# A change to a kernel

A Trainium2 kernel in raw Bass. Each change is traced through the code before it is run; then its result is given, and at the end why.

## The inputs

The reference program's inputs, by name, type and shape:

~~~text
L0_attn_video: float32 [8, 512, 128]
L0_attn_Wq: float32 [128, 128]
L0_attn_bq: float32 [128]
L0_attn_Wk: float32 [128, 128]
L0_attn_bk: float32 [128]
L0_attn_Wv: float32 [128, 128]
L0_attn_bv: float32 [128]
L0_attn_Wo: float32 [128, 128]
L0_attn_bo: float32 [128]
L0_attn_proj: float32 [32, 8]
L0_attn_W1: float32 [512, 128]
L0_attn_b1: float32 [512]
L0_attn_W2: float32 [128, 512]
L0_attn_b2: float32 [128]
L0_attn_g2: float32 [128]
L0_attn_be2: float32 [128]
L0_attn_g3: float32 [128]
L0_attn_be3: float32 [128]
L0_ffn_gate_W: float32 [8, 128]
L0_ffn_gate_b: float32 [8]
L0_ffn_wi_W: float32 [512, 128]
L0_ffn_wi_b: float32 [512]
L0_ffn_wo_W: float32 [128, 512]
L0_ffn_wo_b: float32 [128]
L0_ffn_lora_A: float32 [8, 4, 128]
L0_ffn_lora_B: float32 [8, 512, 4]
L0_c: float32 [8, 128]
L0_wmod: float32 [128, 768]
L1_attn_wq: float32 [128, 1024]
L1_attn_wk: float32 [128, 1024]
L1_attn_wv: float32 [128, 1024]
L1_attn_wo: float32 [1024, 128]
L1_attn_W1: float32 [16, 64, 64]
L1_attn_b1: float32 [16, 1, 64]
L1_attn_theta: float32 [16, 64, 1]
L1_attn_theta_bias: float32 [16, 1, 1]
L1_attn_alpha: float32 [64]
L1_attn_gamma: float32 [16, 1, 64]
L1_attn_beta: float32 [16, 1, 64]
L1_ffn_W_r: float32 [128, 128]
L1_ffn_W_k: float32 [128, 128]
L1_ffn_W_v: float32 [128, 128]
L1_ffn_mu_r: float32 [128]
L1_ffn_mu_k: float32 [128]
L1_c: float32 [8, 128]
L1_wmod: float32 [128, 768]
~~~

## The kernel

This version passes the check below. Parts that the changes do not touch are left out, as marked.

~~~python
from contextlib import ExitStack
import numpy as np
import concourse.bass as bass
from concourse import mybir
F32 = mybir.dt.float32
BF16 = mybir.dt.bfloat16
ALU = mybir.AluOpType
ACT = mybir.ActivationFunctionType
AX = mybir.AxisListType.X
B, N, D = 8, 512, 128
PAIRS = B // 2
T = N // 128
H0, DH, M = 16, 8, 32
FEAT = H0 * M
G = FEAT // 128
FF = 512
NF = FF // 128
E, R = 8, 4
GA = E + E * R
H, HD, K = 16, 64, 64
NJ = N // K
HW = H * HD
HP = H // 2
HH = H // 2
HALF = HH * HD
C = HD + 1
EPS_K, LN_EPS, TTT_EPS = 1e-4, 1e-5, 1e-6
NORM = DH ** -0.25
ROOT_HD = 8.0
def views(spec):
    where, at = {}, 0
    for name, width in spec:
        where[name] = (at, width)
        at += width
    return where, at
PACKS = {
# ... lines 37 to 39 left out
    "compose": [("wqT", HP * D), ("wo", HP * D)],
    "attn": [("ident", 128), ("wq", D), ("wk", D), ("wv", D), ("half_square", H0), ("proj", FEAT)],
    "attn2": [("ctx_mask", 128), ("wo0", D), ("w1", FF), ("w2", NF * D)],
    "expert": [("gate_a", GA), ("wi", FF), ("wof", NF * D), ("lora_b", FF), ("first", E)],
# ... lines 44 to 47 left out
def shape_constants():
    head_of_dim = np.arange(D) // DH
    head_of_feat = np.arange(FEAT) // M
    same = (head_of_dim[:, None] == head_of_feat[None, :]).astype(np.float32)
    return {
        "ident": np.eye(128, dtype=np.float32),
        "proj_mask": same * np.float32(NORM),
        "ctx_mask": (np.arange(128)[:, None] % M // DH == np.arange(128)[None, :] // M).astype(np.float32),
        "half_square": (head_of_dim[:, None] == np.arange(H0)[None, :]).astype(np.float32) * np.float32(0.5 * NORM * NORM),
        "first": np.tile(np.arange(E, 0, -1, dtype=np.float32)[None, :], (128, 1)),
        "token_rate": np.tile(1.0 / np.arange(1, K + 1, dtype=np.float32), 2)[:, None].astype(np.float32),
    }
(LN1_STATS, LN1, QKV, Q_SHIFT, K_MAX, STABLE, K_SHIFT, K_FEATURES, CONTEXT, Q_FEATURES, ATTEND, ATTN_T, PROJECT, LN2, FF1, FF2,
 LN3, LN4, GATE, LORA, EXPERT1, EXPERT2, LN5, N_STEPS) = range(24)
(MIX_STATS, MIX_NORM, MIX_SHIFT, MIX_IN, MIX_OUT, N_MIX) = range(6)
SLOTS = 2 * NJ
FIRST_ORDER = "1010111010010110100101100101010111010100001010"
ROUND_ORDER = "rk1k0ls10navqsnzbcql0avzk0kbdlc1aedvz1wleb1wavqkyzcy0lfbcqdfkalevzdwnybeav0zokck01flbdq0qcwaeyvz1dqfblwo11kncayvze10dbqk1lfec1wy0wlyadvz1bf0ea0vkzoqwq1cly0bdckffeaqvzobdlkw10cavzlewbyyd0cavmz0bfdekqkl0fcqeawwvyzy1dofk0lfmq10eaw0vzb0qlcyd1mbo1ewcqya1vz0bcfdn1defwyewy1offm0o1m"
LAST_ORDER = "rkmslmavzbkclsavzkqbdqclkaevlzwydbaevwzkcbkcldqyfaevzmwqdlfbkayvzceoqbfldcwklavymzbecfdkqavzwelbdocqkwayvzlmdqfybaevwzfykceblodfkcwavqydzlbfeawvykqzcqbckledofawyvzqebldfwqceayvkzmbdwqcolfeyawkvdmzybfelwofcayvzqbcdfqemwoydewmyffmommmmm"
PER_TOKEN = {"v": SLOTS, "z": SLOTS, "w": SLOTS, "y": SLOTS, "0": N_STEPS, "1": N_STEPS, "r": 1, "s": 2, "k": SLOTS, "l": SLOTS, "a": SLOTS, "b": SLOTS, "c": SLOTS, "d": SLOTS,
             "q": SLOTS, "e": SLOTS, "f": SLOTS, "o": NJ, "m": 2 * N_MIX}
WARM = {
    "h2T1_0": 14, "umT1_0": 6, "h3T0_0": 4, "h3T1_0": 20, "fq11_0": 12, "o6_3": 8, "o7_3": 8,
}
def turns():
    taken = dict.fromkeys(PER_TOKEN, 0)
    for what in FIRST_ORDER + ROUND_ORDER.replace("n", "") + (PAIRS - 2) * ROUND_ORDER.replace("n", "m") + LAST_ORDER:
        pair, step = divmod(taken[what], PER_TOKEN[what])
        taken[what] += 1
        if pair < PAIRS:
            yield what, pair, step
    assert all(taken[what] >= PAIRS * n for what, n in PER_TOKEN.items()), taken
PER_BATCH = [f"ln{n}_{what}" for n in range(1, 6) for what in ("var", "std", "hat")]
PER_BATCH += ["k_max_ready", "k_stab_ready", "k_shifted", "k_exp", "q_exp", "x_layer0"]
PER_PAIR = [
    "x_moved", "dve_step", "rate_sig", "w_started",
    "w_ready", "z_squared", "z_var", "z_std", "scale_ready", "g_hat", "grad_base", "grad_ready", "k_scaled", "dw_done",
    "zq_squared", "zq_inv", "zq_ready", "att_step", "zq_var", "zq_std", "ln6_var", "ln6_std", "ln6_hat", "mix_ready", "key_ready", "x_ttt", "x_final",
]
def build(nc, a, out):
    with ExitStack() as ctx:
        def sb(name, shape, dtype=F32):
            return ctx.enter_context(nc.sbuf_tensor(name, shape, dtype))
        def new_sem(name):
            return ctx.enter_context(nc.semaphore(name))
        ps = ctx.enter_context(nc.psum_tensor("ps", [128, 8, 512], F32))
        bank = [ps[:, i, :] for i in range(8)]
        tile = {n: sb(f"pack_{n}", [128, views(PACKS[n])[1]]) for n in ("cols", "attn", "attn2", "expert", "ttt", "rows")}
        def part(pack, name):
            at, width = views(PACKS[pack])[0][name]
            return tile[pack][:, at:at + width]
        cT = tile["cols"][:, 0:2 * B].rearrange("p (l b) -> p l b", l=2)
        b_q0, b_k0, g2, be2, mu_r, mu_k, alpha, token_rate, b_1, b_i, betaT, gammaT = (
            part("cols", n) for n in ("bq", "bk", "g2", "be2", "mu_r", "mu_k", "alpha", "token_rate", "b1", "bi", "beta", "gamma"))
        ident, w_q0, w_k0, w_v0, half_square, proj_bd = (part("attn", n) for n in ("ident", "wq", "wk", "wv", "half_square", "proj"))
        w_o0, w_1 = (part("attn2", n) for n in ("wo0", "w1"))
        ctx_mask = part("attn2", "ctx_mask")
        w_2 = part("attn2", "w2").rearrange("p (f d) -> p f d", f=NF)
        w_ga, w_i, lora_b, first = (part("expert", n) for n in ("gate_a", "wi", "lora_b", "first"))
        w_of = part("expert", "wof").rearrange("p (f d) -> p f d", f=NF)
        w_k1, w_q1, w_r, w_kf, w_vf = (part("ttt", n) for n in ("wk1", "wq1", "w_r", "w_kf", "w_vf"))
# ... lines 109 to 127 left out
        L = []
        for u in range(2):
            tiles = sb(f"tiles{u}", [128, 6, N])
            rows_ = sb(f"feats{u}", [128, 4, 512])
            L.append(dict(
# ... lines 133 to 135 left out
                qT=tiles[:, 2, :], q2=tiles[:, 3, :], kT=tiles[:, 4, :], k2=tiles[:, 5, :],
                v=sb(f"v{u}", [128, T, D]), qmax=sb(f"qmax{u}", [128, T, H0]), qd=sb(f"qd{u}", [128, T, H0]), qf=tiles[:, 2:6, :],
                big=rows_, ek=sb(f"ek{u}", [128, T, G, 129]), kmax=sb(f"kmax{u}", [128, T, H0]),
                kmx=sb(f"kmx{u}", [128, H0]), stab=sb(f"stab{u}", [H0, 1]), sd=sb(f"sd{u}", [H0, H0]),
                ctx=sb(f"ctx{u}", [128, G, 36]), y=sb(f"y{u}", [128, T, D]),
                lg=sb(f"lg{u}", [128, T, E]), lm=sb(f"lm{u}", [128, T]), eq=sb(f"eq{u}", [128, T, E]),
                um=sb(f"um{u}", [128, T, E * R]), umT=sb(f"umT{u}", [128, N]),
            ))
            L[u]["rden"] = L[u]["qmax"]
        xc_pair = sb("xc", [128, 2, NJ, D])
        h3_pair = sb("h3", [128, 2, NJ, 2, K])
# ... lines 147 to 188 left out
        s_mean = mix_k[0:C, 0:H]
        names = [f"{n}_{u}" for n in PER_BATCH for u in range(2)] + PER_PAIR
        names += [f"filled_{i}" for i in range(8)] + [f"drained_{i}" for i in range(8)]
        S = {n: new_sem(n) for n in names}
# ... lines 193 to 206 left out
        def loaded(eng, name):
            eng.wait_ge(loaded_sem[name], 16 * len(loads[name]))
        LEVELS = HD.bit_length() - 1
        N_LAYER0_SET = 6
        N_POOL_SET = N_LAYER0_SET + 4 + 10 + 1 + LEVELS + LEVELS + 1 + 1 + 5 + 1 + 2
# ... lines 212 to 215 left out
        def chunk(p, j):
            return h3_pair[:, p % 2, j, :, :].rearrange("p b t -> p (b t)")
        def slot_of(p, s):
            return (p, s, s // 2, s % 2, SLOTS * p + s, slice(HH * (s % 2), HH * (s % 2 + 1)), slice(HALF * (s % 2), HALF * (s % 2 + 1)))
        @block.tensor
        def _(pe):
# ... lines 222 to 224 left out
            def begin(name):
                first = 8 - ring[1]
                b = first + ring[0] % ring[1]
                ring[0] += 1
                if count[b]:
                    pe.wait_ge(S[f"drained_{b}"], count[b])
                count[b] += 1
                for _ in range(WARM.get(name, 0)):
                    mm(bank[b], ident_bf[:, :], ident_bf[:, :].unsqueeze(1).broadcast_to([128, 4, 128]), start=True, stop=True)
                fills[name] = (b, count[b])
                return b
            def end(ins, b):
                ins.then_inc(S[f"filled_{b}"], 1)
            def ready(name):
                b, n = fills[name]
                pe.wait_ge(S[f"drained_{b}"], n)
# ... lines 241 to 248 left out
            for g in range(HP):
                last = mm(bank[1][:, 0:D], betaT[:, g:g + 1].broadcast_to([128, 128]), s_wo[:, g, :], start=(g == 0), stop=(g == HP - 1))
            last.then_inc(pe_set, 1)
            loaded(pe, "attn")
# ... lines 253 to 255 left out
            def transposed_hat(name, p, u, sem):
                b = begin(f"{name}{u}_{p}")
                pe.wait_ge(S[f"{sem}_{u}"], p + 1)
                for t in range(T):
                    last = nc.tensor.transpose(bank[b][:, t * 128:(t + 1) * 128], L[u]["hat"][:, t, :], ident[:, :])
                end(last, b)
            def layer0(p, step, u):
                l = L[u]
                if step == LN1:
                    transposed_hat("hT", p, u, "ln1_hat")
                elif step == QKV:
                    ready(f"hT{u}_{p}")
                    for n, (w, name) in enumerate(((w_q0, "qT"), (w_k0, "kT"))):
                        b = begin(f"{name}{u}_{p}")
                        end(mm(bank[b], w[:, :], l["hT"][:, :], start=True, stop=True), b)
                    b = begin(f"v{u}_{p}")
                    for t in range(T):
                        last = mm(bank[b][:, t * D:(t + 1) * D], l["hT"][:, t * 128:(t + 1) * 128], w_v0[:, :], start=True, stop=True)
                    end(last, b)
                    b = begin(f"gates{u}_{p}")
                    for k in range(2):
                        last = mm(bank[b][:, k * D:(k + 1) * D], mod_all[:, 2 + 3 * k, 2 * p + u:2 * p + u + 1].broadcast_to([128, 128]),
                                  ident, start=True, stop=True)
                    end(last, b)
                elif step in (Q_SHIFT, K_MAX):
                    name, src = ("xq", "qT") if step == Q_SHIFT else ("xk", "kT")
                    ready(f"{src}{u}_{p}")
                    if step == Q_SHIFT:
                        b = begin(f"dq{u}_{p}")
                        for t in range(T):
                            last = mm(bank[b][:, t * H0:(t + 1) * H0], l["q2"][:, t * 128:(t + 1) * 128], half_square[:, :], start=True, stop=True)
                        end(last, b)
                    for t in range(T):
                        b = begin(f"{name}{u}{t}_{p}")
                        end(mm(bank[b], l[src][:, t * 128:(t + 1) * 128], proj_bd[:, :], start=True, stop=True), b)
                elif step == STABLE:
                    b = begin(f"kmT{u}_{p}")
                    pe.wait_ge(S[f"k_max_ready_{u}"], p + 1)
                    end(nc.tensor.transpose(bank[b][0:H0, 0:128], l["kmx"][:, :], ident[:, :]), b)
                elif step == Q_FEATURES:
                    pe.wait_ge(S[f"q_exp_{u}"], T * (p + 1))
                    for g in range(G):
                        b = begin(f"fq{u}{g}_{p}")
                        for t in range(T):
                            last = nc.tensor.transpose(bank[b][:, t * 128:(t + 1) * 128], l["big"][:, t, g * 128:(g + 1) * 128], ident[:, :])
                        end(last, b)
                    b = begin(f"ctxT{u}_{p}")
                    ready(f"ctx{u}_{p}")
                    for n in range(2):
                        last = nc.tensor.transpose(bank[b][:, n * 128:(n + 1) * 128], l["y"][:, n, :], ident[:, :])
                    end(last, b)
                elif step == K_SHIFT:
                    b = begin(f"kb{u}_{p}")
                    pe.wait_ge(S[f"k_stab_ready_{u}"], p + 1)
                    for t in range(T):
                        o = bank[b][:, t * H0:(t + 1) * H0]
                        mm(o, l["k2"][:, t * 128:(t + 1) * 128], half_square[:, :], start=True, stop=False)
                        last = mm(o, ones[0:H0, :], l["sd"][:, :], start=False, stop=True)
                    end(last, b)
                elif step == CONTEXT:
                    loaded(pe, "attn2")
                    pe.wait_ge(S[f"k_exp_{u}"], T * (p + 1))
                    ready(f"v{u}_{p}")
                    b = begin(f"ctx{u}_{p}")
                    for at, sums in ((0, False), (256, True)):
                        for t in range(T):
                            for g in range(G):
                                rows_g = slice(32 * g, 32 * g + 32)
                                last = mm(bank[b][rows_g, at:at + 129], ones[:, 0:32] if sums else l["v"][:, t, rows_g], l["ek"][:, t, g, :],
                                          start=(t == 0), stop=(t == T - 1))
                    end(last, b)
# ... lines 327 to 359 left out
                elif step == FF2:
# ... lines 361 to 363 left out
                    for t in range(T):
                        o = bank[b][:, t * D:(t + 1) * D]
                        mm(o, l["kT"][:, t * 128:(t + 1) * 128], ident[:, :], start=True, stop=False, is_transpose=True)
                        for f in range(NF):
                            last = mm(o, l["big"][:, f, t * 128:(t + 1) * 128], w_2[:, f, :], start=False, stop=(f == NF - 1))
                    end(last, b)
                elif step == LN4:
# ... lines 371 to 390 left out
                elif step == EXPERT2:
# ... lines 392 to 394 left out
                    for t in range(T):
                        for f in range(NF):
                            last = mm(bank[b][:, t * D:(t + 1) * D], l["big"][:, f, t * 128:(t + 1) * 128], w_of[:, f, :],
                                      start=(f == 0), stop=(f == NF - 1))
                    end(last, b)
                elif step == LN5:
                    transposed_hat("h3T", p, u, "ln5_hat")
            def turned(name, src, wait):
                b = begin(name)
                wait()
                for g in range(4):
                    last = nc.tensor.transpose(bank[b][:, g * 128:(g + 1) * 128], src[:, g * 128:(g + 1) * 128], ident[:, :])
                end(last, b)
            def predict(b, src, f):
                for h in range(HH * f, HH * (f + 1)):
                    for c in range(2):
                        last = mm(bank[b][64 * c:64 * c + 64, (h % HH) * HD:(h % HH + 1) * HD],
                                  src[:, h, 64 * c:64 * c + 64], w_sb[:, f, c, h % HH, :], start=True, stop=True)
                end(last, b)
            def gate_row(b, p, k, n):
                for c in range(2):
                    last = mm(bank[b][64 * c:64 * c + 64, 0:D], mod_all[:, k, 2 * p + c:2 * p + c + 1].broadcast_to([128, 64]), ident,
                              start=True, stop=True)
                end(last, b)
            def start_state(p, f):
                for n in (2 * f, 2 * f + 1):
                    if p:
                        pe.wait_ge(S["w_ready"], (SLOTS + 2) * p - 1 + f)
                    elif count[n]:
                        pe.wait_ge(S[f"drained_{n}"], count[n])
                    for part in range(3):
                        last = mm(bank[n][0:C, :], ident_bf[0:C, 0:C],
                                  w_parts[:, part, HH * f:HH * (f + 1), :].rearrange("c h d -> c (h d)"),
                                  start=(part == 0), stop=(part == 2), skip_group_check=True)
                last.then_inc(S["w_started"], 1)
            def start(p):
                for u in range(2):
                    ready(f"h3T{u}_{p}")
                b = begin(f"rate_{p}")
                for j in range(NJ):
                    last = mm(bank[b][:, j * H:(j + 1) * H], chunk(p, j), w_theta[:, :], start=True, stop=True)
                end(last, b)
                gate_row(begin(f"g_att_{p}"), p, 8, 0)
# ... lines 438 to 473 left out
            def attended(p, j):
                b = begin(f"o{j}_{p}")
                for f in range(2):
                    ready(f"zT_{SLOTS * p + 2 * j + f}")
                mm(bank[b][:, 0:D], chunk(p, j), w_qo[:, :], start=True, stop=False)
                for g in range(HP):
                    last = mm(bank[b][:, 0:D], zT[:, g, :], g_wo[:, g, :], start=False, stop=(g == HP - 1))
                end(last, b)
# ... lines 482 to 523 left out
        def filled(eng, name):
            b, n = fills[name]
            eng.wait_ge(S[f"filled_{b}"], n)
            return bank[b]
        def drained(name):
            return S[f"drained_{fills[name][0]}"]
        def ready(eng, name):
            b, n = fills[name]
            eng.wait_ge(S[f"drained_{b}"], n)
        @block.scalar
        def _(act):
            loaded(act, "mod")
            nc.scalar.activation(s_sig[:, :, :], cT, ACT.Sigmoid).then_inc(act_set, 1)
            act.wait_ge(pe_set, 2)
            nc.scalar.copy(w_qo[:, :], bank[0][:, 0:D])
            nc.scalar.copy(bc_out1[:, :], bank[1][:, 0:D]).then_inc(act_set, 1)
            loaded(act, "attn")
            act.wait_ge(dve_set, 3)
            act.wait_ge(pool_set, N_LAYER0_SET)
            def root(name, src, dst, u=None, scale=1.0, eps=LN_EPS):
                key = name if u is None else f"{name}_{u}"
                nc.scalar.activation(dst, src, ACT.Sqrt, bias=eps, scale=scale).then_inc(S[key], 1)
            def modulated(name, dst, shift, scl_):
                src = filled(act, name)
                nc.scalar.activation(dst, src, ACT.Identity, bias=shift, scale=scl_)\
                   .then_inc(drained(name), 1)
            def layer0(p, step, u):
                l, c = L[u], 2 * p + u
                roots = {LN1_STATS: "ln1", PROJECT: "ln2", FF2: "ln3", LN3: "ln4", EXPERT2: "ln5"}
                if step == LN1:
                    modulated(f"hT{u}_{p}", l["hT"][:, :], mod_all[:, 0, c:c + 1], mod_all[:, 1, c:c + 1])
                elif step == QKV:
                    for name, dst, dst2, bias in (("qT", "qT", "q2", b_q0), ("kT", "kT", "k2", b_k0)):
                        src = filled(act, f"{name}{u}_{p}")
                        nc.scalar.activation(l[dst][:, :], src, ACT.Identity, bias=bias[:, :])
                        nc.scalar.activation(l[dst2][:, :], src, ACT.Square, bias=bias[:, :]).then_inc(drained(f"{name}{u}_{p}"), 1)
                    src = filled(act, f"gates{u}_{p}")
                    nc.scalar.copy(g_ab0[:, u, :, :].rearrange("p k d -> p (k d)"), src[:, 0:2 * D]).then_inc(drained(f"gates{u}_{p}"), 1)
                elif step == K_MAX:
                    for t in range(T):
                        src = filled(act, f"xk{u}{t}_{p}")
                        nc.scalar.copy(l["ek"][:, t, :, 0:128], src.rearrange("p (g f) -> p g f", g=G)).then_inc(drained(f"xk{u}{t}_{p}"), 1)
                elif step == STABLE:
                    for t in range(T):
                        ready(act, f"xq{u}{t}_{p}")
                        nc.scalar.activation(l["big"][:, t, :], l["big"][:, t, :], ACT.Exp).then_inc(S[f"q_exp_{u}"], 1)
                elif step == Q_FEATURES:
                    ready(act, f"kb{u}_{p}")
                    for g in range(G):
                        src = filled(act, f"fq{u}{g}_{p}")
                        nc.scalar.activation(l["qf"][:, g, :], src, ACT.Identity, bias=EPS_K).then_inc(drained(f"fq{u}{g}_{p}"), 1)
                    src = filled(act, f"ctxT{u}_{p}")
                    nc.scalar.copy(l["ctx"][:, :, 0:32], src[:, 0:128].rearrange("p (g d) -> p g d", g=G))
                    nc.scalar.copy(l["ctx"][:, :, 32:36], src[:, 128:256].rearrange("p (g h e) -> p g h e", g=G, e=DH)[:, :, :, 0]).then_inc(drained(f"ctxT{u}_{p}"), 1)
                elif step == K_FEATURES:
                    for t in range(T):
                        act.wait_ge(S[f"k_shifted_{u}"], T * p + t + 1)
                        nc.scalar.activation(l["ek"][:, t, :, 0:128], l["ek"][:, t, :, 0:128], ACT.Exp).then_inc(S[f"k_exp_{u}"], 1)
                elif step == ATTN_T:
                    src = filled(act, f"attnT{u}_{p}")
                    nc.scalar.copy(l["q2"][:, :], src).then_inc(drained(f"attnT{u}_{p}"), 1)
                elif step == LN2:
                    modulated(f"x1T{u}_{p}", l["kT"][:, :], be2[:, :], g2[:, :])
                elif step in (FF1, EXPERT1):
                    name, bias = ("f1", b_1) if step == FF1 else ("f2", b_i)
                    for f in range(NF):
                        src = filled(act, f"{name}{u}{f}_{p}")
                        nc.scalar.activation(l["big"][:, f, :], src, ACT.Relu, bias=bias[:, f:f + 1]).then_inc(drained(f"{name}{u}{f}_{p}"), 1)
                elif step == LN4:
                    modulated(f"h2T{u}_{p}", l["hT"][:, :], mod_all[:, 3, c:c + 1], mod_all[:, 4, c:c + 1])
                elif step == LORA:
                    src = filled(act, f"umT{u}_{p}")
                    nc.scalar.copy(l["umT"][0:E * R, :], src[0:E * R, :]).then_inc(drained(f"umT{u}_{p}"), 1)
                elif step == LN5:
                    if p == 0:
# ... lines 599 to 608 left out
            def state(f):
                nc.scalar.copy(w_sb[:, f, :, :, :].rearrange("p b h d -> p (b h d)"),
                               ps[0:C, 2 * f:2 * f + 2, :].rearrange("p a c -> p (a c)")).then_inc(S["w_ready"], 1)
            def split_heads(key, dst, f):
                src = filled(act, key).rearrange("p (g t) -> p g t", g=4)
                d = dst[0:HD, HH * f:HH * (f + 1), :].rearrange("p (g e) t -> p g e t", e=2)
                nc.scalar.copy(d[:, :, 0, :], src[0:HD])
                nc.scalar.copy(d[:, :, 1, :], src[HD:128]).then_inc(drained(key), 1)
            def start(p):
                ready(act, f"rate_{p}")
                nc.scalar.activation(eta[:, :, :], eta[:, :, :], ACT.Sigmoid).then_inc(S["rate_sig"], 1)
                src = filled(act, f"g_att_{p}")
                if p >= 2:
                    act.wait_ge(S["x_ttt"], NJ * (p - 1))
                nc.scalar.copy(g_att[:, p % 2, :], src[:, 0:D]).then_inc(drained(f"g_att_{p}"), 1)
            def slot(what, p, s):
                p, s, j, f, g, hs, cols = slot_of(p, s)
                if what == "k":
                    src = filled(act, f"k1_{g}")
                    if g >= 2:
                        act.wait_ge(S["k_scaled"], g - 1)
                    nc.scalar.copy(k_tok[:, cols], src).then_inc(drained(f"k1_{g}"), 1)
                elif what == "l":
                    split_heads(f"kT_{g}", kT1, f)
# ... lines 633 to 645 left out
                elif what == "e":
# ... lines 647 to 649 left out
                    nc.scalar.activation(sqq, src, ACT.Square).then_inc(S["zq_squared"], 1)
                    nc.scalar.copy(zq_hat[:, cols], src).then_inc(drained(f"zq_{g}"), 1)
                elif what == "w":
                    act.wait_ge(S["zq_var"], g + 1)
                    nc.scalar.activation(qstd[:, hs], qsum[:, hs], ACT.Sqrt, bias=TTT_EPS, scale=1.0 / HD).then_inc(S["zq_std"], 1)
                elif what == "f":
                    src = filled(act, f"zT_{g}")
                    nc.scalar.copy(zT[:, 4 * f:4 * f + 4, :].rearrange("p g t -> p (g t)"), src).then_inc(drained(f"zT_{g}"), 1)
            def attended(p, j):
                src = filled(act, f"o{j}_{p}")
                if NJ * p + j >= 2:
                    act.wait_ge(S["x_ttt"], NJ * p + j - 1)
                nc.scalar.copy(att1[:, j % 2, :], src[:, 0:D]).then_inc(drained(f"o{j}_{p}"), 1)
            def mixing(p, step):
                half, step = divmod(step, N_MIX)
                n = 2 * p + half
                if step == MIX_STATS:
                    act.wait_ge(S["ln6_var"], n + 1)
                    nc.scalar.activation(std6[:, :], mv6[:, :, 1], ACT.Sqrt, bias=LN_EPS).then_inc(S["ln6_std"], 1)
                    if half == 0:
                        src = filled(act, f"g_mix_{p}")
                        nc.scalar.copy(g_mix[:, :], src[:, 0:D]).then_inc(drained(f"g_mix_{p}"), 1)
                elif step == MIX_NORM:
                    src = filled(act, f"h4_{n}").rearrange("p (j b t) -> p j b t", j=4, b=2)
# ... lines 674 to 699 left out
        def _(dve):
            V = nc.vector
            steps = [0]
            def counted(ins, sem):
                steps[0] += 1
                ins.then_inc(sem, 1)
                return steps[0]
            def link0(ins):
                dve.wait_ge(set_step, counted(ins, set_step))
# ... lines 709 to 711 left out
            link0(V.tensor_tensor(rate[:, :], token_rate, alpha, ALU.add))
            link0(V.tensor_scalar(rate[:, :], rate[:, :], 0.0, -ROOT_HD / HD, ALU.max, ALU.mult))
            V.tensor_scalar(mu_r, mu_r, -1.0, None, ALU.add)
            V.tensor_scalar(mu_k, mu_k, -1.0, None, ALU.add)
# ... lines 716 to 721 left out
            link0(V.tensor_scalar(size, gv, -1.0, None, ALU.mult))
            link0(V.tensor_tensor(size, size, gv, ALU.max))
            link0(V.tensor_scalar(size, size, 0.25, None, ALU.max))
            link0(V.scalar_tensor_tensor(gv, sign, -1.0, size, ALU.add, ALU.mult))
            loaded(dve, "attn")
            V.tensor_tensor(proj_bd, proj_bd, s_mask, ALU.mult).then_inc(dve_set, 2)
            dve.wait_ge(dve_set, 3)
            dve.wait_ge(pool_set, N_LAYER0_SET)
            def go_on(ins):
                return counted(ins, S["dve_step"])
            def settled(n):
                dve.wait_ge(S["dve_step"], n)
            def link(ins):
                settled(go_on(ins))
            def over(ap, n):
                return ap.unsqueeze(1).broadcast_to([128, n, D])
            def norm_stats(name, u, src):
                l = L[u]
                for t in range(T):
                    n = go_on(V.bn_stats(l["stats"][:, t, :], src[:, t, :]))
                settled(n)
                for t in range(T):
                    last = V.bn_aggr(l["mv"][:, t, :], l["stats"][:, t, :])
                last.then_inc(S[f"{name}_var_{u}"], 1)
            def norm_apply(name, p, u, src):
                l = L[u]
                dve.wait_ge(S[f"{name}_std_{u}"], p + 1)
                link(V.reciprocal(l["inv"][:, :], l["std"][:, :]))
                for t in range(T):
                    last = V.tensor_scalar(l["hat"][:, t, :], src[:, t, :], l["mv"][:, t, 0:1], l["inv"][:, t:t + 1],
                                           ALU.subtract, ALU.mult)
                last.then_inc(S[f"{name}_hat_{u}"], 1)
            def add_row(name, p, u, row):
                src = filled(dve, f"{name}{u}_{p}").rearrange("p (t d) -> p t d", t=T)
                V.tensor_tensor(L[u]["y"][:, :, :], src, over(row[:, :], T), ALU.add).then_inc(drained(f"{name}{u}_{p}"), 1)
                ready(dve, f"{name}{u}_{p}")
            biased = [0, 0]
            def layer0(p, step, u):
                l = L[u]
                if step == LN1_STATS:
                    dve.wait_ge(x_loaded[u], 16 * (p + 1))
                    norm_stats("ln1", u, x[:, u, :, :])
                elif step == LN1:
                    if p:
                        filled(dve, f"h3T{u}_{p - 1}")
                    norm_apply("ln1", p, u, x[:, u, :, :])
                elif step == QKV:
                    src = filled(dve, f"v{u}_{p}").rearrange("p (t d) -> p t d", t=T)
                    V.tensor_tensor(l["v"][:, :, :], src, over(bc_v0[:, :], T), ALU.add).then_inc(drained(f"v{u}_{p}"), 1)
                    ready(dve, f"gates{u}_{p}")
                    V.tensor_tensor(gg3[:, u, 0, :], g_ab0[:, u, 0, :], bc_g3[:, :], ALU.mult)
                    link(V.tensor_tensor(gg3[:, u, 1, :], g_ab0[:, u, 0, :], bc_be3[:, :], ALU.mult))
                    go_on(V.tensor_tensor(g_ab0[:, u, 0, :], g_ab0[:, u, 1, :], bc_wo[:, :], ALU.mult))
                elif step == Q_SHIFT:
                    src = filled(dve, f"dq{u}_{p}")
                    V.tensor_copy(l["qd"][:, :, :].rearrange("p t h -> p (t h)"), src[:, 0:T * H0]).then_inc(drained(f"dq{u}_{p}"), 1)
                    for t in range(T):
                        src = filled(dve, f"xq{u}{t}_{p}").rearrange("p (h m) -> p h m", h=H0)
                        link(V.tensor_reduce(l["qmax"][:, t, :], src, AX, ALU.max))
                        if t == 0:
                            ready(dve, f"dq{u}_{p}")
                        link(V.tensor_tensor(l["qmax"][:, t, :], l["qmax"][:, t, :], l["qd"][:, t, :], ALU.add))
                        V.tensor_tensor(l["big"][:, t, :].rearrange("p (h m) -> p h m", h=H0), src,
                                        l["qmax"][:, t, :].unsqueeze(2).broadcast_to([128, H0, M]), ALU.subtract)\
                         .then_inc(drained(f"xq{u}{t}_{p}"), 1)
                elif step == K_MAX:
                    for t in range(T):
                        ready(dve, f"xk{u}{t}_{p}")
                        n = go_on(V.tensor_reduce(l["kmax"][:, t, :].rearrange("p (g h) -> p g h", g=G), l["ek"][:, t, :, 0:128].rearrange("p g (h m) -> p g h m", m=M), AX, ALU.max))
                    settled(n)
                    V.tensor_reduce(l["kmx"][:, :], l["kmax"][:, :, :].rearrange("p t h -> p h t"), AX, ALU.max).then_inc(S[f"k_max_ready_{u}"], 1)
                elif step == STABLE:
                    src = filled(dve, f"kmT{u}_{p}")
                    V.tensor_reduce(l["stab"][:, :], src[0:H0, 0:128], AX, ALU.max).then_inc(drained(f"kmT{u}_{p}"), 1)
                    ready(dve, f"kmT{u}_{p}")
                    V.tensor_scalar(l["sd"][:, :], ident[0:H0, 0:H0], l["stab"][:, :], None, ALU.mult).then_inc(S[f"k_stab_ready_{u}"], 1)
                elif step == K_SHIFT:
                    src = filled(dve, f"kb{u}_{p}")
                    V.tensor_copy(l["kmax"][:, :, :].rearrange("p t h -> p (t h)"), src[:, 0:T * H0]).then_inc(drained(f"kb{u}_{p}"), 1)
                    ready(dve, f"kb{u}_{p}")
                    for t in range(T):
                        e = l["ek"][:, t, :, 0:128].rearrange("p g (h m) -> p g h m", m=M)
                        off = l["kmax"][:, t, :].rearrange("p (g h) -> p g h", g=G).unsqueeze(3).broadcast_to([128, G, H0 // G, M])
                        V.tensor_tensor(e, e, off, ALU.subtract)\
                         .then_inc(S[f"k_shifted_{u}"], 1)
                elif step == CONTEXT:
                    loaded(dve, "attn2")
                    src = filled(dve, f"ctx{u}_{p}")
                    V.scalar_tensor_tensor(l["y"][:, 0, :], src[:, 0:128], src[:, 128:129], ctx_mask, ALU.add, ALU.mult)
                    V.scalar_tensor_tensor(l["y"][:, 1, :], src[:, 256:384], src[:, 384:385], ctx_mask, ALU.add, ALU.mult).then_inc(drained(f"ctx{u}_{p}"), 1)
                elif step == ATTEND:
                    for half in range(2):
                        src = filled(dve, f"num{u}{half}_{p}").rearrange("p (t c) -> p t c", t=2)[:, :, 0:36 * G].rearrange("p t (g e) -> p t g e", g=G)
                        den = l["rden"][:, 2 * half:2 * half + 2, :].rearrange("p t (g h) -> p t g h", g=G)
                        link(V.reciprocal(den, src[:, :, :, 32:36]))
                        for t in (2 * half, 2 * half + 1):
                            last = V.tensor_tensor(l["y"][:, t, :].rearrange("p (g h d) -> p g h d", g=G, d=DH),
                                                   src[:, t % 2, :, 0:32].rearrange("p g (h d) -> p g h d", d=DH),
                                                   den[:, t % 2].unsqueeze(3).broadcast_to([128, G, H0 // G, DH]), ALU.mult)
                        last.then_inc(drained(f"num{u}{half}_{p}"), 1)
                    biased[u] = go_on(V.tensor_tensor(x[:, u, :, :], x[:, u, :, :], over(gg3[:, u, 1, :], T), ALU.add))
                elif step == PROJECT:
                    add_row("y1", p, u, bc_o0)
# ... lines 825 to 830 left out
                elif step == LN3:
                    dve.wait_ge(S[f"ln3_var_{u}"], p + 1)
                    for t in range(T):
                        V.scalar_tensor_tensor(l["y"][:, t, :], l["y"][:, t, :], l["mv"][:, t, 0:1], gg3[:, u, 0, :], ALU.subtract, ALU.mult)
                    dve.wait_ge(S[f"ln3_std_{u}"], p + 1)
                    link(V.reciprocal(l["inv"][:, :], l["std"][:, :]))
                    settled(biased[u])
                    for t in range(T):
                        n = go_on(V.scalar_tensor_tensor(x[:, u, t, :], l["y"][:, t, :], l["inv"][:, t:t + 1], x[:, u, t, :], ALU.mult, ALU.add))
                    settled(n)
                    norm_stats("ln4", u, x[:, u, :, :])
                elif step == LN4:
                    norm_apply("ln4", p, u, x[:, u, :, :])
                elif step == GATE:
                    loaded(dve, "expert")
                    src = filled(dve, f"gate{u}_{p}")[:, 0:T * GA].rearrange("p (t c) -> p t c", t=T)
                    lg, eq, lm = l["lg"][:, :, :], l["eq"][:, :, :], l["lm"]
                    link(V.tensor_tensor(lg, src[:, :, 0:E], bc_gate[:, :].unsqueeze(1).broadcast_to([128, T, E]), ALU.add))
                    link(V.tensor_reduce(lm[:, :], lg, AX, ALU.max))
                    link(V.tensor_tensor(eq, lg, lm[:, :].unsqueeze(2).broadcast_to([128, T, E]), ALU.is_ge))
                    link(V.tensor_tensor(eq, eq, first[:, :].unsqueeze(1).broadcast_to([128, T, E]), ALU.mult))
                    link(V.tensor_reduce(lm[:, :], eq, AX, ALU.max))
                    link(V.tensor_tensor(eq, eq, lm[:, :].unsqueeze(2).broadcast_to([128, T, E]), ALU.is_equal))
                    V.tensor_tensor(l["um"][:, :, :].rearrange("p t (e r) -> p t e r", e=E),
                                    src[:, :, E:E + E * R].rearrange("p t (e r) -> p t e r", e=E),
                                    eq.unsqueeze(3).broadcast_to([128, T, E, R]), ALU.mult).then_inc(drained(f"gate{u}_{p}"), 1)
                elif step == EXPERT1:
                    dve.wait_ge(S[f"ln4_hat_{u}"], p + 1)
                    biased[u] = go_on(V.tensor_tensor(x[:, u, :, :], x[:, u, :, :], over(g_ab0[:, u, 0, :], T), ALU.add))
                elif step == EXPERT2:
                    src = filled(dve, f"y3{u}_{p}").rearrange("p (t d) -> p t d", t=T)
# ... lines 862 to 869 left out
            def heads(ap):
                return ap.rearrange("p (h d) -> p h d", h=HH)
            def per_head(ap):
                return ap.unsqueeze(2).broadcast_to([ap.shape[0], HH, HD])
            half_way = [0, 0]
            def slot(what, p, s):
                p, s, j, f, g, hs, cols = slot_of(p, s)
                if what == "a":
                    dve.wait_ge(S["z_squared"], g + 1)
                    V.tensor_reduce(ssum[:, hs], heads(sq[:, :]), AX, ALU.add).then_inc(S["z_var"], 1)
                elif what == "z":
                    dve.wait_ge(S["z_std"], g + 1)
                    link(V.reciprocal(zinv[:, hs], zstd[:, hs]))
                    V.tensor_tensor(heads(zhat[:, cols]), heads(filled(dve, f"z_{g}")), per_head(zinv[:, hs]), ALU.mult).then_inc(drained(f"z_{g}"), 1)
                    V.tensor_tensor(scl[:, hs], zinv[:, hs], eta[:, j, hs], ALU.mult).then_inc(S["scale_ready"], 1)
                elif what == "b":
# ... lines 886 to 888 left out
                    ready(dve, f"z_{g}")
                    half_way[0] = go_on(V.tensor_tensor(tmp[:, :], gbase[:, cols], zhat[:, cols], ALU.mult))
                    half_way[1] = go_on(V.tensor_reduce(c12[:, f, 0, :], heads(gbase[:, cols]), AX, ALU.add))
                elif what == "c":
                    settled(half_way[0])
                    link(V.tensor_reduce(c12[:, f, 1, :], heads(tmp[:, :]), AX, ALU.add))
                    link(V.tensor_tensor(heads(tmp[:, :]), heads(zhat[:, cols]), per_head(c12[:, f, 1, :]), ALU.mult))
                    V.tensor_tensor(gbase[:, cols], gbase[:, cols], tmp[:, :], ALU.subtract).then_inc(S["grad_base"], 1)
                    settled(half_way[1])
                    dve.wait_ge(S["grad_base"], g + 1)
# ... lines 899 to 901 left out
                elif what == "e":
                    dve.wait_ge(S["zq_squared"], g + 1)
                    V.tensor_reduce(qsum[:, hs], heads(sqq), AX, ALU.add).then_inc(S["zq_var"], 1)
                elif what == "y":
                    dve.wait_ge(S["zq_std"], g + 1)
                    V.reciprocal(qinv[:, hs], qstd[:, hs]).then_inc(S["zq_inv"], 1)
            def start(p):
                if p == 0:
                    dve.wait_ge(pool_set, N_POOL_SET)
                src = filled(dve, f"rate_{p}")[:, 0:NJ * H].rearrange("p (j h) -> p j h", j=NJ)
                V.tensor_tensor(eta[:, :, :], src, bc_tb[:, :].unsqueeze(1).broadcast_to([128, NJ, H]), ALU.add).then_inc(drained(f"rate_{p}"), 1)
                dve.wait_ge(S["rate_sig"], p + 1)
                link(V.tensor_scalar(eta[:, :, :], eta[:, :, :], rate[:, :], None, ALU.mult))
            def mixing(p, step):
                half, step = divmod(step, N_MIX)
                n = 2 * p + half
                xh = xc_pair[:, p % 2, 4 * half:4 * half + 4, :]
                if step == MIX_STATS:
                    dve.wait_ge(S["x_ttt"], NJ * p + 4 * half + 4)
                    for j in range(4):
                        k = go_on(V.bn_stats(stats6[:, j, :], xh[:, j, :]))
                    settled(k)
                    for j in range(4):
                        last = V.bn_aggr(mv6[:, j, :], stats6[:, j, :])
                    last.then_inc(S["ln6_var"], 1)
                elif step == MIX_NORM:
                    dve.wait_ge(S["ln6_std"], n + 1)
                    link(V.reciprocal(inv6[:, :], std6[:, :]))
                    for j in range(4):
                        last = V.tensor_scalar(hat6[:, j, :], xh[:, j, :], mv6[:, j, 0:1], inv6[:, j:j + 1], ALU.subtract, ALU.mult)
                    last.then_inc(S["ln6_hat"], 1)
                elif step == MIX_SHIFT:
                    ready(dve, f"h4_{n}")
                    V.tensor_tensor(diff[:, :, :, 1:K], h4[:, :, :, 1:K], h4[:, :, :, 0:K - 1], ALU.subtract)
                    V.tensor_tensor(diff[:, 1:4, :, 0], h4[:, 1:4, :, 0], h4[:, 0:3, :, K - 1], ALU.subtract)
                    if half == 0:
                        V.tensor_copy(diff[:, 0, :, 0], h4[:, 0, :, 0])
                        link(V.tensor_copy(h4_last[:, :], h4[:, 3, :, K - 1]))
                    else:
                        link(V.tensor_tensor(diff[:, 0, :, 0], h4[:, 0, :, 0], h4_last[:, :], ALU.subtract))
                    V.scalar_tensor_tensor(mix_k[:, :], diff_flat, mu_k[:, :], h4_flat, ALU.mult, ALU.add).then_inc(S["mix_ready"], 1)
                    V.scalar_tensor_tensor(mix_r[:, :], diff_flat, mu_r[:, :], h4_flat, ALU.mult, ALU.add).then_inc(S["mix_ready"], 1)
                elif step == MIX_OUT:
# ... lines 945 to 949 left out
                    o3 = diff_flat.rearrange("p (j d) -> p j d", j=4)
                    link(V.tensor_tensor(o3, o3, over(g_mix[:, :], 4), ALU.mult))
                    V.tensor_tensor(xh, xh, o3, ALU.add).then_inc(S["x_final"], 1)
            steps[0] = 0
# ... lines 954 to 964 left out
            def load(name):
                for dst, src in loads[name]:
                    sp.dma_start(dst, src).then_inc(loaded_sem[name], 16)
            def load_x(p):
                for u in range(2):
                    if p:
                        sp.wait_ge(S[f"ln5_hat_{u}"], p)
                    sp.dma_start(x[:, u, :, :], x_dram[2 * p + u, :, :, :]).then_inc(x_loaded[u], 16)
            def move_x(p):
                if p >= 2:
                    sp.wait_ge(out_stored, 64 * (p - 1))
                for b in range(2):
                    sp.wait_ge(S[f"x_layer0_{b}"], p + 1)
                    for odd in range(2):
                        sp.dma_start(xc_pair[64 * b:64 * b + 64, p % 2, :, :].rearrange("p (t o) d -> p t o d", o=2)[:, :, odd, :],
                                     x[64 * odd:64 * odd + 64, b, :, :]).then_inc(S["x_moved"], 16)
                sp.wait_ge(S["x_moved"], 64 * (p + 1))
            def store(p, half):
                sp.wait_ge(S["x_final"], 2 * p + half + 1)
                for b in range(2):
                    sp.dma_start(out_dram[2 * p + b, :, 4 * half:4 * half + 4, :],
                                 xc_pair[64 * b:64 * b + 64, p % 2, 4 * half:4 * half + 4, :]).then_inc(out_stored, 16)
# ... lines 987 to 1002 left out
        def _(pool):
            P = nc.gpsimd
            done = [0]
            def then(ins):
                done[0] += 1
                ins.then_inc(pool_set, 1)
                pool.wait_ge(pool_set, done[0])
# ... lines 1010 to 1057 left out
            def heads(ap):
                return ap.rearrange("p (h d) -> p h d", h=HH)
            def per_head(ap):
                return ap.unsqueeze(2).broadcast_to([128, HH, HD])
            def slot(what, p, s):
                p, s, j, f, g, hs, cols = slot_of(p, s)
                if what == "z":
# ... lines 1065 to 1070 left out
                    P.tensor_tensor(k_sc[:, hs, 0:HD], heads(k_tok[:, cols]), per_head(scl[:, hs]), ALU.mult)
                    P.tensor_copy(k_sc[:, hs, HD:C], scl[:, hs].unsqueeze(2)).then_inc(S["k_scaled"], 1)
                elif what == "y":
                    ready(pool, f"zq_{g}")
                    pool.wait_ge(S["zq_inv"], g + 1)
                    P.tensor_tensor(heads(zq_hat[:, cols]), heads(zq_hat[:, cols]), per_head(qinv[:, hs]), ALU.mult).then_inc(S["zq_ready"], 1)
            def attended(p, j):
                ready(pool, f"o{j}_{p}")
                n, at = NJ * p + j, att1[:, j % 2, :]
                P.tensor_tensor(at, at, bc_out1[:, :], ALU.add).then_inc(S["att_step"], 1)
                pool.wait_ge(S["att_step"], 2 * n + 1)
                ready(pool, f"g_att_{p}")
                P.tensor_tensor(at, at, g_att[:, p % 2, :], ALU.mult).then_inc(S["att_step"], 1)
                pool.wait_ge(S["att_step"], 2 * n + 2)
                if j == 0:
                    pool.wait_ge(S["x_moved"], 64 * (p + 1))
                to = xc_pair[:, p % 2, j, :]
                P.tensor_tensor(to, to, at, ALU.add).then_inc(S["x_ttt"], 1)
# ... lines 1089 to 1093 left out
def laid_out(i):
    v = {n: np.asarray(x) for n, x in i.items()}
    col = lambda n: v[n].reshape(-1, 128).T
    row = lambda n: v[n].reshape(1, -1)
# ... lines 1098 to 1102 left out
    parts = {
        "cols": dict(c0=v["L0_c"].T, c1=v["L1_c"].T, bq=col("L0_attn_bq"), bk=col("L0_attn_bk"), g2=col("L0_attn_g2"), be2=col("L0_attn_be2"),
                     mu_r=col("L1_ffn_mu_r"), mu_k=col("L1_ffn_mu_k"), alpha=np.tile(v["L1_attn_alpha"], 2)[:, None],
# ... lines 1106 to 1108 left out
        "attn": dict(ident=const["ident"], wq=v["L0_attn_Wq"].T, wk=v["L0_attn_Wk"].T, wv=v["L0_attn_Wv"].T, half_square=const["half_square"],
                     proj=np.tile(v["L0_attn_proj"].T, (H0, H0))),
# ... lines 1111 to 1122 left out
def kernel(**inputs):
    import concourse.bacc as bacc
    from concourse.bass_utils import run_bass_kernel_spmd
    arrays = laid_out(inputs)
    nc = bacc.Bacc("TRN2", target_bir_lowering=False, num_devices=1, dynamic_dma_scratch_size=1024)
    aps = {n: nc.dram_tensor(f"in_{n}", v.shape, mybir.dt.from_np(v.dtype), kind="ExternalInput").ap() for n, v in arrays.items()}
    out = nc.dram_tensor("out_x", (B, N, D), F32, kind="ExternalOutput").ap()
    build(nc, aps, out)
    r = run_bass_kernel_spmd(nc, [{f"in_{n}": v for n, v in arrays.items()}], core_ids=[0])
    return r.results[0]["out_x"]
~~~

## The check

Each version is built for the chip and then run in the instruction-level simulator with its race detector on. The run must end, and the outputs must be finite and agree with the reference within bounds. A version can fail by a data race, a semaphore race, a deadlock, NaN or inf, wrong values, a read of memory that it has not written, or a refusal by the build. The simulator fills memory that was never written with NaN and refuses most reads of bytes that still belong to an earlier tile.

## Change 1, to the kernel above

~~~diff
--- before.py
+++ after.py
@@ -78,7 +78,7 @@
             yield what, pair, step
     assert all(taken[what] >= PAIRS * n for what, n in PER_TOKEN.items()), taken
 PER_BATCH = [f"ln{n}_{what}" for n in range(1, 6) for what in ("var", "std", "hat")]
-PER_BATCH += ["k_max_ready", "k_stab_ready", "k_shifted", "k_exp", "q_exp", "x_layer0"]
+PER_BATCH += ["k_max_ready", "k_stab_ready", "k_shifted", "q_shifted", "k_exp", "q_exp", "x_layer0"]
 PER_PAIR = [
     "x_moved", "dve_step", "rate_sig", "w_started",
     "w_ready", "z_squared", "z_var", "z_std", "scale_ready", "g_hat", "grad_base", "grad_ready", "k_scaled", "dw_done",
@@ -285,9 +285,14 @@
                         for t in range(T):
                             last = mm(bank[b][:, t * H0:(t + 1) * H0], l["q2"][:, t * 128:(t + 1) * 128], half_square[:, :], start=True, stop=True)
                         end(last, b)
-                    for t in range(T):
-                        b = begin(f"{name}{u}{t}_{p}")
-                        end(mm(bank[b], l[src][:, t * 128:(t + 1) * 128], proj_bd[:, :], start=True, stop=True), b)
+                    into = [begin(f"{name}{u}{g}_{p}") for g in range(G)]
+                    for t in range(T):
+                        for g in range(G):
+                            rows_g = slice(32 * g, 32 * g + 32)
+                            last = mm(bank[into[g]][:, t * 128:(t + 1) * 128], l[src][rows_g, t * 128:(t + 1) * 128],
+                                      proj_bd[rows_g, g * 128:(g + 1) * 128], start=True, stop=True)
+                            if t == T - 1:
+                                end(last, into[g])
                 elif step == STABLE:
                     b = begin(f"kmT{u}_{p}")
                     pe.wait_ge(S[f"k_max_ready_{u}"], p + 1)
@@ -559,14 +564,19 @@
                         nc.scalar.activation(l[dst2][:, :], src, ACT.Square, bias=bias[:, :]).then_inc(drained(f"{name}{u}_{p}"), 1)
                     src = filled(act, f"gates{u}_{p}")
                     nc.scalar.copy(g_ab0[:, u, :, :].rearrange("p k d -> p (k d)"), src[:, 0:2 * D]).then_inc(drained(f"gates{u}_{p}"), 1)
+                elif step == Q_SHIFT:
+                    for g in range(G):
+                        src = filled(act, f"xq{u}{g}_{p}")
+                        nc.scalar.copy(l["big"][:, :, g * 128:(g + 1) * 128], src.rearrange("p (t f) -> p t f", t=T)).then_inc(drained(f"xq{u}{g}_{p}"), 1)
                 elif step == K_MAX:
-                    for t in range(T):
-                        src = filled(act, f"xk{u}{t}_{p}")
-                        nc.scalar.copy(l["ek"][:, t, :, 0:128], src.rearrange("p (g f) -> p g f", g=G)).then_inc(drained(f"xk{u}{t}_{p}"), 1)
+                    for g in range(G):
+                        src = filled(act, f"xk{u}{g}_{p}")
+                        nc.scalar.copy(l["ek"][:, :, g, 0:128], src.rearrange("p (t f) -> p t f", t=T)).then_inc(drained(f"xk{u}{g}_{p}"), 1)
                 elif step == STABLE:
-                    for t in range(T):
-                        ready(act, f"xq{u}{t}_{p}")
-                        nc.scalar.activation(l["big"][:, t, :], l["big"][:, t, :], ACT.Exp).then_inc(S[f"q_exp_{u}"], 1)
+                    for g in range(G):
+                        act.wait_ge(S[f"q_shifted_{u}"], G * p + g + 1)
+                        features = l["big"][:, :, g * 128:(g + 1) * 128]
+                        nc.scalar.activation(features, features, ACT.Exp).then_inc(S[f"q_exp_{u}"], 1)
                 elif step == Q_FEATURES:
                     ready(act, f"kb{u}_{p}")
                     for g in range(G):
@@ -775,19 +785,20 @@
                 elif step == Q_SHIFT:
                     src = filled(dve, f"dq{u}_{p}")
                     V.tensor_copy(l["qd"][:, :, :].rearrange("p t h -> p (t h)"), src[:, 0:T * H0]).then_inc(drained(f"dq{u}_{p}"), 1)
-                    for t in range(T):
-                        src = filled(dve, f"xq{u}{t}_{p}").rearrange("p (h m) -> p h m", h=H0)
-                        link(V.tensor_reduce(l["qmax"][:, t, :], src, AX, ALU.max))
-                        if t == 0:
+                    for g in range(G):
+                        features = l["big"][:, :, g * 128:(g + 1) * 128].rearrange("p t (h m) -> p t h m", m=M)
+                        ready(dve, f"xq{u}{g}_{p}")
+                        src = features
+                        qmax = l["qmax"][:, :, 4 * g:4 * g + 4]
+                        link(V.tensor_reduce(qmax, src, AX, ALU.max))
+                        if g == 0:
                             ready(dve, f"dq{u}_{p}")
-                        link(V.tensor_tensor(l["qmax"][:, t, :], l["qmax"][:, t, :], l["qd"][:, t, :], ALU.add))
-                        V.tensor_tensor(l["big"][:, t, :].rearrange("p (h m) -> p h m", h=H0), src,
-                                        l["qmax"][:, t, :].unsqueeze(2).broadcast_to([128, H0, M]), ALU.subtract)\
-                         .then_inc(drained(f"xq{u}{t}_{p}"), 1)
+                        link(V.tensor_tensor(qmax, qmax, l["qd"][:, :, 4 * g:4 * g + 4], ALU.add))
+                        V.tensor_tensor(features, src, qmax.unsqueeze(3).broadcast_to([128, T, 4, M]), ALU.subtract).then_inc(S[f"q_shifted_{u}"], 1)
                 elif step == K_MAX:
-                    for t in range(T):
-                        ready(dve, f"xk{u}{t}_{p}")
-                        n = go_on(V.tensor_reduce(l["kmax"][:, t, :].rearrange("p (g h) -> p g h", g=G), l["ek"][:, t, :, 0:128].rearrange("p g (h m) -> p g h m", m=M), AX, ALU.max))
+                    for g in range(G):
+                        ready(dve, f"xk{u}{g}_{p}")
+                        n = go_on(V.tensor_reduce(l["kmax"][:, :, 4 * g:4 * g + 4], l["ek"][:, :, g, 0:128].rearrange("p t (h m) -> p t h m", m=M), AX, ALU.max))
                     settled(n)
                     V.tensor_reduce(l["kmx"][:, :], l["kmax"][:, :, :].rearrange("p t h -> p h t"), AX, ALU.max).then_inc(S[f"k_max_ready_{u}"], 1)
                 elif step == STABLE:
~~~

### Trace

1. The hunks, in order.
   - `PER_BATCH` gains `q_shifted`, so two semaphores are added.
   - PE, `Q_SHIFT`/`K_MAX`: four K=128 matmuls of N=512, one bank per t, become sixteen K=32 matmuls of N=128, one bank per g. All four `begin` calls come first.
   - ACT gains a `Q_SHIFT` step copying `xq` banks into `big`. `K_MAX` copies by g into `ek`. `STABLE` waits `q_shifted` and applies Exp by g.
   - DVE `Q_SHIFT` reads `big` instead of PSUM and subtracts in place. `K_MAX` loops by g into `kmax`.

2. Semaphores. `PER_BATCH` holds 15+7=22 names, times 2 is 44. `PER_PAIR` has 27 and the bank pairs 16, giving 87 in `S`. The Trainium skill gives 256 per NeuronCore. The handful of set and load semaphores outside `S` leaves ample room.

3. Is the block arithmetic equal to the full product? `G` = 512/128 = 4 and `T` = 4. Feature block g covers features 128g to 128g+127, hence heads 4g to 4g+3 (M=32), hence dims 32g to 32g+31 (DH=8). `s_mask` zeroes `proj_bd` outside each head, provided it is the `proj_mask` constant, whose loading is not printed. So dropping the other 96 rows removes only zero terms. For g=3: rows 96:128, columns 384:512; heads 12 to 15. The values agree.

4. Are the matmul operands legal? `l[src][rows_g, ...]` and `proj_bd[rows_g, ...]` start on the same partition, one of 0/32/64/96, with 32 rows. The tensor-engine page of the Trainium skill describes exactly these row tiles and lists those starts. Output is 128 partitions by 128 fp32, within one bank: t=0 writes columns 0:128, t=3 writes 384:512. The definition of `mm` lies in left-out lines, so how the row position is set is unseen. Printed `CONTEXT` already gives it output partition 96, but that is the column side, so a small uncertainty stays.

5. Do different row tiles write one bank together? The PSUM page makes that a collision. Matmul (t,g) writes `bank[into[g]]`. At t=0 the four row tiles go to four banks. At t=1, g=0 returns to `into[0]` with row tile 0 again. Each bank therefore sees one row tile only, if the four `into` entries are distinct. `start=True` clears bits, not data, and no group accumulates across matmuls, so the t columns survive.

6. Are the four distinct? `begin` gives `8 - ring[1]` plus a rotating index. State occupies banks 0 to 3 (`ps[0:C, 2 * f:2 * f + 2, :]`), so the later ring can be banks 4 to 7. The lines setting `ring` are left out, but four consecutive indices are distinct in any ring of four or more. With four, `dq` at bank 4 means xq0..2 at 5, 6, 7 and xq3 at 4.

7. Does beginning all four first block on `dq`? xq3 needs `drained_4` for `dq`. `end(last, b)` for `dq` precedes the list, and DVE begins `Q_SHIFT` with the `tensor_copy` that drains it, before any wait on xq. The cycle does not form. For `K_MAX`, `begin` of xk waits on the drains of whatever its banks held before; where that is xq, the drain is now done by ACT's `Q_SHIFT` copies, which wait only on `filled`.

8. Does the new ACT step create a cross-turn cycle? ACT formerly passed `Q_SHIFT` without waiting. A ring bank filled in an earlier turn and drained by ACT only in a later one could now hold PE up. Printed layer-0 ACT drains occur in their own step (`hT`, `qT`, `gates`, `xk`, `fq`, `ctxT`, `attnT`, `f1`, `umT`). For slots, `k`, `l`, `f`, `attended` and `start` drain names that fit their own letter. `z_g` is drained on DVE at letter `z`. Before the change DVE already had to see `dq` and four xq fills inside this turn, which walks every bank of a four-bank ring. A bank held for a later DVE turn would already have stopped that version. Some slot fills on PE are left out, so an ACT-held bank there cannot be excluded entirely; none is visible.

9. `big`, first batch: ACT waits `filled` xq g, writes `big[:, :, 128g:128g+128]` from `p (t f)`, and increments `drained`. DVE's `ready` waits that same count before `tensor_reduce`. The bank's next fill needs the same drain, so no foreign increment meets the wait. Next pair: earlier readers of `big` are the PE matmuls of `EXPERT2`, issued before xq. The Trainium skill states matmuls complete in program order, so the xq fill covers that WAR.

10. In-place subtract. `link` waits for the reduce, then for the add, so `features` and `qmax` are settled. Shapes: `features` [128,4,4,32], reduced [128,4,4], `qmax[:, :, 4g:4g+4]` [128,4,4], broadcast to [128,4,4,32]. Input and output patterns match exactly. `qd` is read after `ready` on `dq` at g=0, and the other trips follow on the same queue after that wait.

11. `q_shifted`: DVE increments once per g, 4 per pair. ACT waits `G * p + g + 1`: 1 at p=0,g=0; 7 at p=1,g=2; 16 at p=3,g=3. Only DVE increments it, in g order. Exp raises `q_exp` four times, and PE waits `T * (p + 1)`, with T=G=4. Row counts per t become column blocks per g, but PE waits for all of them.

12. The removed ACT wait `ready(act, f"xq{u}{t}_{p}")` guarded DVE's write; `q_shifted` replaces it. DVE's PSUM reads of xq are gone, so ACT's drain alone frees those banks.

13. `qmax` is also `rden`. The last subtract reading it is followed by `q_shifted`, `q_exp`, PE `fq`, ACT and the `num` fill before `ATTEND` writes it. In the next pair the xq chain lies behind `num` drains. Ordered.

14. `ek` and `kmax`. ACT writes `ek[:, :, g, 0:128]`, leaving column 128 alone. DVE reads the same block after `ready` on xk g and fills `kmax` columns 4g:4g+4. `settled(n)` at the last count covers all four reduces before `kmx`. `K_SHIFT` walks t across all g, but DVE has by then waited for every xk. ACT's Exp follows `k_shifted`. Head order in `kmax` is unchanged.

15. Weighing. The riskiest new access is four row tiles running together in PSUM, closed by `bank[into[g]]`, which keeps one row tile per bank. Second is ACT's earlier write of `big`, closed by `ready(dve, f"xq{u}{g}_{p}")` and the new `q_shifted` wait. What remains is unseen: the definition of `mm` and its use at partition 96, and PE slot fills against ACT's new wait. The forecast is that the version passes.

Verdict before the run: it passes the check (chance of passing: 84 in 100).

### Result

The version passed the check.

## Why change 1 passed

A near version failed with a data race:

~~~text
PsumBankConflict: PSUM bank conflict (core 0): PE WRITE(ps) and the earlier PE WRITE(ps) both use PSUM bank 0, partitions 0-31, and nothing orders them: the earlier instruction is PE instruction #50 and engine PE is only synchronized with PE instructions through #37. PSUM collision: two Tensor Engine matmuls from different row tiles (stationary operands at SBUF partitions 32 and 0, tiling mode 32x128) write the same PSUM bank quadrant (partitions 0-127 and 0-127) without ordering. The PE array runs different row tiles of one tiling mode concurrently; on trn2 this is NRT error 1004 (PSUM_COLLISION) at 4 or more fp32 columns per matmul and silently wrong sums at 1-2 columns.
[cut]
~~~

From that version to this one (the hunks that bear on the fault; 2 others are left out):

~~~diff
--- before.py
+++ after.py
@@ -286,13 +286,12 @@
                             last = mm(bank[b][:, t * H0:(t + 1) * H0], l["q2"][:, t * 128:(t + 1) * 128], half_square[:, :], start=True, stop=True)
                         end(last, b)
-                    into = [begin(f"{name}{u}{t}_{p}") for t in range(T)]
-                    for turn in range(T):
+                    into = [begin(f"{name}{u}{g}_{p}") for g in range(G)]
+                    for t in range(T):
                         for g in range(G):
-                            t = (turn + g) % T
                             rows_g = slice(32 * g, 32 * g + 32)
-                            last = mm(bank[into[t]][:, g * 128:(g + 1) * 128], l[src][rows_g, t * 128:(t + 1) * 128],
+                            last = mm(bank[into[g]][:, t * 128:(t + 1) * 128], l[src][rows_g, t * 128:(t + 1) * 128],
                                       proj_bd[rows_g, g * 128:(g + 1) * 128], start=True, stop=True)
-                            if turn == T - 1:
-                                end(last, into[t])
+                            if t == T - 1:
+                                end(last, into[g])
                 elif step == STABLE:
                     b = begin(f"kmT{u}_{p}")
~~~

The riskiest place is the PE loop that replaces one K=128 matmul with four K=32 matmuls on rows `32 * g` onward. These are four row tiles, and the PSUM page of the Trainium skill says different row tiles may not access one bank at the same time; software must order them. The line that keeps this right is `last = mm(bank[into[g]][:, t * 128:(t + 1) * 128], ...`: row tile g writes only the bank `into[g]`, at t = 0 to 3.

The near version wrote `bank[into[t]]` with `t = (turn + g) % T`. Within one turn the four tiles hit four banks, but across turns a bank changes tile: `into[0]` is written by g=0 at turn 0 and by g=3 at turn 1; `into[1]` by g=1, then g=0. The second pair has the shape of the message: row tiles at partitions 32 and 0, one bank, both PE writes, "nothing orders them". Which loop trip is #50 is not printed. Rotation staggers the tiles but orders nothing.

With one bank per g, each bank holds all t for one feature block, so the ACT copies and DVE loops go by g too. The rest holds: `ready(dve, f"xq{u}{g}_{p}")` orders the copy into `big` before the reduce, and `q_shifted` orders the subtract before Exp.

The trace in hindsight. Step 5 decided it: "Each bank therefore sees one row tile only", the property the near version lacked.

Step 6 is false in "State occupies banks 0 to 3 ... so the later ring can be banks 4 to 7" only if read as the ring throughout: the message shows bank 0 in use at PE #50, so the early ring includes bank 0. The trace said "later", and distinctness needs only four or more.

The definition of `mm` (steps 4, 15), the `ring` settings (6) and PE slot fills (8) were left out; the pass settles these doubts for the simulator. Step 3 rested on the unprinted loading of `s_mask`. Chip behaviour is not run.

To carry over. When a matmul is split into row tiles by slicing its contraction partitions, list the bank each row tile writes over all loop trips, not just within one; a bank quadrant that passes from one row tile to another of the same tiling mode needs an ordering, and a rotated loop gives none.
